# Final combine, layer norm and residual stage: pair sums all on the tensor engine, with the norms and residual adds redistributed over the Scalar, Vector and Pool engines

A Trainium2 kernel in raw Bass, reviewed for correctness before it was run.

## The reference

~~~python
import numpy as np
import jax
import jax.numpy as jnp
def _softmax(x, axis=-1):
    return jax.nn.softmax(x, axis=axis)
def _gelu(x):
    return jax.nn.gelu(x, approximate=True)
def _silu(x):
    return jax.nn.silu(x)
def _sigmoid(x):
    return jax.nn.sigmoid(x)
def _layernorm(x, axis=-1, eps=1e-05):
    m = jnp.mean(x, axis=axis, keepdims=True)
    v = jnp.var(x, axis=axis, keepdims=True)
    return (x - m) / jnp.sqrt(v + eps)
def _scatter_add(tgt, idx, src, axis=0):
    return tgt.at[idx].add(src)
def _segment_sum(src, seg, n):
    return jax.ops.segment_sum(src, seg, n)
kernel_name = 'mk_sandwich_d1_jaxref_r8_185eba'
def setup_inputs(seed: int=0):
    np.random.seed(seed)
    _w = jnp.asarray
    def _L0_attn_setup():
        import jax, jax.numpy as jnp
        import numpy as np
        import math
        EMBED = 128
        HEADS = 16
        HEAD_DIM = EMBED // HEADS
        HIDDEN = 512
        NUM_BUCKETS = 32
        MAX_DISTANCE = 128
        LN_EPS = 1e-06
        KQ_EPS = 1e-06
        def _rms_norm(xs, weight):
            xf = xs.astype(jnp.float32)
            var = jnp.mean(jnp.square(xf), axis=-1, keepdims=True)
            ys = xs * jax.lax.rsqrt(var + LN_EPS) * weight
            return ys.astype(xs.dtype)
        def _normalize_kq(kq):
            ss = jnp.sum(jnp.square(kq), axis=-1, keepdims=True)
            return kq * jax.lax.rsqrt(ss + KQ_EPS)
        def _rel_position_bucket(rp):
            rp = -jnp.minimum(rp, 0)
            max_exact = NUM_BUCKETS // 2
            is_small = rp < max_exact
            safe = jnp.maximum(rp, 1).astype(jnp.float32)
            large = max_exact + (jnp.log(safe / max_exact) / math.log(MAX_DISTANCE / max_exact) * (NUM_BUCKETS - max_exact)).astype(jnp.int32)
            large = jnp.minimum(large, NUM_BUCKETS - 1)
            return jnp.where(is_small, rp, large)
        key = jax.random.key(seed)
        ks = jax.random.split(key, 8)
        B, S = (2, 256)
        w = 0.02
        return {'x': jax.random.normal(ks[0], (B, S, EMBED), dtype=jnp.float32), 'ln1_w': jnp.ones((EMBED,), jnp.float32), 'Wq': jax.random.normal(ks[1], (EMBED, EMBED), jnp.float32) * w, 'Wk': jax.random.normal(ks[2], (EMBED, EMBED), jnp.float32) * w, 'Wv': jax.random.normal(ks[3], (EMBED, EMBED), jnp.float32) * w, 'rel_bias': jax.random.normal(ks[4], (NUM_BUCKETS, HEADS), jnp.float32) * w, 'scale': jnp.ones((HEADS,), jnp.float32), 'Wo': jax.random.normal(ks[5], (EMBED, EMBED), jnp.float32) * w, 'ln2_w': jnp.ones((EMBED,), jnp.float32), 'W1': jax.random.normal(ks[6], (EMBED, HIDDEN), jnp.float32) * w, 'W2': jax.random.normal(ks[7], (HIDDEN, EMBED), jnp.float32) * w}
    _L0_attn_in = _L0_attn_setup()
    def _L0_ffn_setup():
        import jax, jax.numpy as jnp
        import numpy as np
        H = 128
        I = 352
        E = 8
        TOP_K = 2
        def _moe(hidden_states, router_w, gate_w, up_w, down_w):
            B, S, Hd = hidden_states.shape
            x = hidden_states.reshape(-1, Hd)
            logits = x @ router_w.T
            probs = jax.nn.softmax(logits.astype(jnp.float32), axis=-1)
            top_w, top_idx = jax.lax.top_k(probs, TOP_K)
            top_w = top_w.astype(x.dtype)
            onehot = jax.nn.one_hot(top_idx, E, dtype=x.dtype)
            w_te = jnp.einsum('tk,tke->te', top_w, onehot)
            g = jnp.einsum('th,eih->tei', x, gate_w)
            u = jnp.einsum('th,eih->tei', x, up_w)
            h = jax.nn.silu(g) * u
            y = jnp.einsum('tei,ehi,te->th', h, down_w, w_te)
            return y.reshape(B, S, Hd)
        key = jax.random.key(seed)
        ks = jax.random.split(key, 5)
        s = 0.02
        return {'hidden_states': jax.random.normal(ks[0], (2, 128, H), dtype=jnp.float32), 'router_w': jax.random.normal(ks[1], (E, H), dtype=jnp.float32) * s, 'gate_w': jax.random.normal(ks[2], (E, I, H), dtype=jnp.float32) * s, 'up_w': jax.random.normal(ks[3], (E, I, H), dtype=jnp.float32) * s, 'down_w': jax.random.normal(ks[4], (E, H, I), dtype=jnp.float32) * s}
    _L0_ffn_in = _L0_ffn_setup()
    _d = {'L0_attn_x': _L0_attn_in['x'], 'L0_attn_ln1_w': _L0_attn_in['ln1_w'], 'L0_attn_Wq': _L0_attn_in['Wq'], 'L0_attn_Wk': _L0_attn_in['Wk'], 'L0_attn_Wv': _L0_attn_in['Wv'], 'L0_attn_rel_bias': _L0_attn_in['rel_bias'], 'L0_attn_scale': _L0_attn_in['scale'], 'L0_attn_Wo': _L0_attn_in['Wo'], 'L0_attn_ln2_w': _L0_attn_in['ln2_w'], 'L0_attn_W1': _L0_attn_in['W1'], 'L0_attn_W2': _L0_attn_in['W2'], 'L0_ffn_router_w': _L0_ffn_in['router_w'], 'L0_ffn_gate_w': _L0_ffn_in['gate_w'], 'L0_ffn_up_w': _L0_ffn_in['up_w'], 'L0_ffn_down_w': _L0_ffn_in['down_w']}
    _x0 = _d['L0_attn_x']
    _d['L0_attn_x'] = jax.random.normal(jax.random.fold_in(jax.random.key(seed), 1), (8, 512, 128), dtype=_x0.dtype)
    del _x0
    return _d
def reference(L0_attn_x, L0_attn_ln1_w, L0_attn_Wq, L0_attn_Wk, L0_attn_Wv, L0_attn_rel_bias, L0_attn_scale, L0_attn_Wo, L0_attn_ln2_w, L0_attn_W1, L0_attn_W2, L0_ffn_router_w, L0_ffn_gate_w, L0_ffn_up_w, L0_ffn_down_w):
    def _L0_attn_ref(x, ln1_w, Wq, Wk, Wv, rel_bias, scale, Wo, ln2_w, W1, W2):
        import jax, jax.numpy as jnp
        import numpy as np
        import math
        EMBED = 128
        HEADS = 16
        HEAD_DIM = EMBED // HEADS
        HIDDEN = 512
        NUM_BUCKETS = 32
        MAX_DISTANCE = 128
        LN_EPS = 1e-06
        KQ_EPS = 1e-06
        def _rms_norm(xs, weight):
            xf = xs.astype(jnp.float32)
            var = jnp.mean(jnp.square(xf), axis=-1, keepdims=True)
            ys = xs * jax.lax.rsqrt(var + LN_EPS) * weight
            return ys.astype(xs.dtype)
        def _normalize_kq(kq):
            ss = jnp.sum(jnp.square(kq), axis=-1, keepdims=True)
            return kq * jax.lax.rsqrt(ss + KQ_EPS)
        def _rel_position_bucket(rp):
            rp = -jnp.minimum(rp, 0)
            max_exact = NUM_BUCKETS // 2
            is_small = rp < max_exact
            safe = jnp.maximum(rp, 1).astype(jnp.float32)
            large = max_exact + (jnp.log(safe / max_exact) / math.log(MAX_DISTANCE / max_exact) * (NUM_BUCKETS - max_exact)).astype(jnp.int32)
            large = jnp.minimum(large, NUM_BUCKETS - 1)
            return jnp.where(is_small, rp, large)
        B, S, E = x.shape
        xn = _rms_norm(x, ln1_w)
        q = (xn @ Wq).reshape(B, S, HEADS, HEAD_DIM)
        k = (xn @ Wk).reshape(B, S, HEADS, HEAD_DIM)
        v = (xn @ Wv).reshape(B, S, HEADS, HEAD_DIM)
        q = _normalize_kq(q)
        k = _normalize_kq(k)
        pos = jnp.arange(S, dtype=jnp.int32)
        bucket = _rel_position_bucket(pos[None, :] - pos[:, None])
        bias = rel_bias[bucket]
        bias = jnp.transpose(bias, (2, 0, 1))[None]
        attn = jnp.einsum('bqhd,bkhd->bhqk', q, k) + bias
        attn = attn * scale[None, :, None, None]
        causal = pos[None, :] - pos[:, None] < 0
        attn = jnp.where(causal[None, None], attn, -1000000.0)
        attn = jax.nn.softmax(attn, axis=-1)
        y = jnp.einsum('bhqk,bkhd->bqhd', attn, v).reshape(B, S, E)
        y = y @ Wo + x
        z = _rms_norm(y, ln2_w)
        z = jax.nn.relu(z @ W1) @ W2
        return z + y
    def _L0_ffn_ref(hidden_states, router_w, gate_w, up_w, down_w):
        import jax, jax.numpy as jnp
        import numpy as np
        H = 128
        I = 352
        E = 8
        TOP_K = 2
        def _moe(hidden_states, router_w, gate_w, up_w, down_w):
            B, S, Hd = hidden_states.shape
            x = hidden_states.reshape(-1, Hd)
            logits = x @ router_w.T
            probs = jax.nn.softmax(logits.astype(jnp.float32), axis=-1)
            top_w, top_idx = jax.lax.top_k(probs, TOP_K)
            top_w = top_w.astype(x.dtype)
            onehot = jax.nn.one_hot(top_idx, E, dtype=x.dtype)
            w_te = jnp.einsum('tk,tke->te', top_w, onehot)
            g = jnp.einsum('th,eih->tei', x, gate_w)
            u = jnp.einsum('th,eih->tei', x, up_w)
            h = jax.nn.silu(g) * u
            y = jnp.einsum('tei,ehi,te->th', h, down_w, w_te)
            return y.reshape(B, S, Hd)
        return _moe(hidden_states, router_w, gate_w, up_w, down_w)
    x = L0_attn_x
    x = x + _layernorm(_L0_attn_ref(_layernorm(x, axis=-1), L0_attn_ln1_w, L0_attn_Wq, L0_attn_Wk, L0_attn_Wv, L0_attn_rel_bias, L0_attn_scale, L0_attn_Wo, L0_attn_ln2_w, L0_attn_W1, L0_attn_W2), axis=-1)
    x = x + _layernorm(_L0_ffn_ref(_layernorm(x, axis=-1), L0_ffn_router_w, L0_ffn_gate_w, L0_ffn_up_w, L0_ffn_down_w), axis=-1)
    return x
_drawn_inputs = setup_inputs
def setup_inputs(seed=0):
    import zlib
    import numpy as np
    out = dict(_drawn_inputs(seed))
    spreads = {'L0_attn_ln1_w': (1.0, 0.6), 'L0_attn_scale': (1.0, 0.6), 'L0_attn_ln2_w': (1.0, 0.6)}
    factors = {'L0_attn_Wq': 8.0,
     'L0_attn_Wk': 7.478,
     'L0_attn_Wv': 4.744,
     'L0_attn_rel_bias': 8.0,
     'L0_attn_Wo': 4.157}
    for name, (base, spread) in spreads.items():
        noise = np.random.default_rng([zlib.crc32(name.encode()), seed]).standard_normal(out[name].shape)
        drawn = base * np.exp(spread * noise) if base else spread * noise
        out[name] = jnp.asarray(drawn.astype(out[name].dtype))
    for name, factor in factors.items():
        out[name] = (out[name] * factor).astype(out[name].dtype)
    return out
~~~

## The kernel before

This version passed the check below.

Parts that the change does not touch are left out, as marked.

~~~python
from contextlib import ExitStack
import numpy as np
import concourse.bass as bass
from concourse import mybir
ALU = mybir.AluOpType
ACT = mybir.ActivationFunctionType
AX = mybir.AxisListType.X
F32 = mybir.dt.float32
BF16 = mybir.dt.bfloat16
I32 = mybir.dt.int32
P = 128
NEG = -1.0e30
RING = 16
INNER = 8
ROWS = 72
UNITS = 5
GROUPS = 4
NU = UNITS * GROUPS
LN_EPS = 1e-5
RMS_EPS = 1e-6
KQ_EPS = 1e-6
RSQRT_SEED = float(0x5F3759DF)
PE_AT = (dict(val=1, turn0=4, turn1=8, xt=-5, qk0=-4, qk1=-2, rx=3, logits=4, vsum=1, o0=3, o1=3, yt=5, wo=6, zt=7, h0=8, h1=9, h2=10, h3=10, ffn_a=12, ffn=13, count=6, peel00=5, peel01=6, peel10=9, peel11=10),
    dict(rx=0, logits=1, vsum=0, count=3, o0=1, o1=2, yt=3, wo=5, zt=6, h0=7, h1=7, h2=7, h3=7, ffn_a=8, ffn=8))
ACT_AT = (dict(val=2, seed=1, xt=-6, qk0=-5, qk1=-2, out0=12, out1=1, rx=2, rexp=6, yt=4, ysq=12, zt=7, h0=8, h1=9, h2=10, h3=10, xb2=3, part0=4, half0=4, last0=6, part1=8, half1=9, last1=10, xar=-7, xa=1),
    dict(out1=0, rx=0, xb2=2, rexp=3, yt=4, zt=6, ysq=6, h0=6, h1=6, h2=7, h3=7, xa=3))
DVE_AT = (dict(norm0=-3, norm1=1, norm2=1, lg=2, top2=3, top2b=3, vsum=0, o0=1, o1=1, wo=4, ffn=13, astat=13, place=5, place2=6, tab0=6, tab1=6, tab2=9, ln=16, xstat=16, xb=19),
    dict(lg=1, top2=1, top2b=2, vsum=0, place=3, place2=3, tab0=4, tab1=17, tab2=21, o0=1, o1=2, wo=5, ffn=8, astat=9, ln=12, xstat=13, xb=15))
POOL_AT = (dict(far=9, yroot=11, aroot=14, xroot=19, sc0=5, sc1=10, sc2=13, sc3=17, sc4=22, sc5=22, sc6=23, sc7=23),
    dict(yroot=6, aroot=9, xroot=13, sc0=3, sc1=4, sc2=4, sc3=5, sc4=5, sc5=6, sc6=7, sc7=8))
WEIGHTS_AT = (14, 3)
FIRST = 24
EARLY = 40
TABLE_AT = (0, 1, 2, 3, 6, 7)
PADS_AT = 32
STEPS = 16
M1_USES = ("rx", "logits", "vsum", "o0", "o1", "yt", "wo", "zt", "h0", "h1", "h2", "h3", "ffn", "count")
ROUTE_USES = ("rx", "logits", "count")
# ... lines 39 to 45 left out
def block_kernel(nc, x_d, ln1_d, wq_d, wk_d, wv_d, rel_d, scale_d, wo_d, ln2_d, w1_d, w2_d,
                 router_d, gate_d, up_d, down_d, out_d):
    NB, S, D = x_d.shape
    BUCKETS, H = rel_d.shape
    DH = D // H
    HID = w1_d.shape[1]
    E, I, _ = gate_d.shape
    T = S // P
    NT = NB * T
    NTOK = NB * S
    HC = HID // P
    IC = [(c * P, min(P, I - c * P)) for c in range((I + P - 1) // P)]
    REGION = NTOK + P
    DUMMY = E * REGION
    STILES = (2 * NTOK + E * (P - 1)) // P
    ROW = D + 2
    WEXP = 2 * I + len(IC) * P
    starts = bucket_starts(BUCKETS, 128)
    assert (S, D, DH, T, H) == (512, P, 8, 4, 16)
    UNUSED = STILES - 2 * NTOK // P
    LAST_ROW = DUMMY + (UNUSED - 1) * P
    assert UNUSED <= E
    slots_d = nc.dram_tensor("slots", [E * REGION + E * P, ROW], F32)
    pads_d = nc.dram_tensor("pads", [E * P, ROW], F32)
    ytok_d = nc.dram_tensor("ytok", [2 * NTOK + 2 * E * P, D], F32)
    parts_d = nc.dram_tensor("parts", [2, 2, 3, P, S], BF16)
    toe_d = nc.dram_tensor("toe", [H, 3 * P], F32)
    TW = 2 * P + 3 * P // 4
    assert starts[-1] <= P
    with ExitStack() as ctx:
        def sb(name, shape, dt=F32):
            return ctx.enter_context(nc.sbuf_tensor(name, shape, dt))
        def sem(name):
            return ctx.enter_context(nc.semaphore(name))
        X = sb("X", [P, NT, D])
        XA = sb("XA", [P, T, D])
        WALL0 = 22528
        arena = sb("arena", [P, WALL0 + E * WEXP])
        KS = arena[:, 0:4096].bitcast(BF16).rearrange("p (h t) -> p h t", h=H)
        QS = arena[:, 4096:8192].bitcast(BF16).rearrange("p (h t) -> p h t", h=H)
        TAB = arena[:, 8192:14336].rearrange("p (h c) -> p h c", h=H)
        V2 = [arena[:, at:at + 2048].rearrange("p (t c) -> p t c", t=T) for at in (WALL0, 14336)]
        V2F = [arena[:, at:at + 1024].rearrange("p (t c) -> p t c", t=2) for at in (WALL0 + 2048, 16384)]
        EB = [arena[:, 17408 + 1024 * u:17408 + 1024 * (u + 1)] for u in range(UNITS)]
        PP = arena[:, WALL0 + 3072:WALL0 + 4608].bitcast(BF16).rearrange("p (m c s) -> p m c s", m=2, c=3)
        QK = arena[:, WALL0 + 4608:WALL0 + 5632].rearrange("p (t c) -> p t c", t=T)
        SQ = arena[:, WALL0 + 5632:WALL0 + 6656].rearrange("p (t c) -> p t c", t=T)
        XAR = arena[:, WALL0 + 6656:WALL0 + 7168].rearrange("p (t c) -> p t c", t=T)
        XART = arena[:, WALL0 + 7168:WALL0 + 7680]
        WALL = arena[:, WALL0:WALL0 + E * WEXP]
        assert E * WEXP >= 7680
        WQKV = sb("WQKV", [P, 3 * D])
        WO = sb("WO", [P, D])
        W1 = sb("W1", [P, HID])
        W2 = sb("W2", [P, HC, D])
        RT = sb("RT", [P, E])
        LNW = sb("LNW", [P, 2])
        SCB = sb("SCB", [P, H])
        IDN = sb("IDN", [P, P])
        NIB = sb("NIB", [P, P], BF16)
        TRI = sb("TRI", [P, P])
        ONES = sb("ONES", [P, P])
        ST = sb("ST", [P, NT, 6])
        MV = sb("MV", [P, NT, 2])
        RSR = sb("RSR", [P, 2, NT])
        NM0 = sb("NM0", [P, 2, NT])
        NWA = sb("NWA", [P, P])
        NWB = sb("NWB", [P, P])
        NWC = sb("NWC", [P, P])
        XSUM = sb("XSUM", [P, NB])
        SS = sb("SS", [P, T * 2 * H])
        RSQ = sb("RSQ", [P, T * 2 * H])
        OS = sb("OS", [P, 2, S])
        RD = sb("RD", [P, T, H])
        YN = sb("YN", [P, T, D])
        YT = sb("YT", [P, S])
        Y = sb("Y", [P, T, D])
        VROW = sb("VROW", [1, D])
        ZT = sb("ZT", [P, S])
        H1T = sb("H1T", [P, HC, S])
        A = sb("A", [P, T, D])
        STP = sb("STP", [P, 2, T, 6])
        MVP = sb("MVP", [P, 2, T, 2])
        SSY = sb("SSY", [P, T])
        RZ = sb("RZ", [P, 4, T])
        NM = sb("NM", [P, 2, T])
        MH = sb("MH", [P, 2 * T])
        IDLE = sb("IDLE", [P, P])
        FEPS = sb("FEPS", [P, 1])
        FNW = sb("FNW", [P, 2, 2 * T])
        XBA = sb("XBA", [P, 2, T, 2, ROW])
        XB = [XBA[:, r] for r in range(2)]
        XBT = sb("XBT", [P, S])
        R = 2 * T
        LG = sb("LG", [P, R, E])
        LG2 = sb("LG2", [P, R, E])
        OH = sb("OH", [P, 2, R, E])
        EQ = sb("EQ", [P, R, E])
        REV = sb("REV", [P, R, E])
        MX = sb("MX", [P, 4, R])
        EX = sb("EX", [P, R, E + 1])
        MM = sb("MM", [P, R, E])
        TB = sb("TB", [P, E])
        POS = sb("POS", [P, R, E])
        PSEL = sb("PSEL", [P, 2, R, E])
        POSF = sb("POSF", [P, 2, R])
        IDX = [sb(f"IDX{r}", [P, 2, R], I32) for r in range(2)]
        PADI = sb("PADI", [P, E], I32)
        EROW = sb("EROW", [P, E])
        AE = sb("AE", [P, E + 1])
        NTE = sb("NTE", [P, E], I32)
        NTF = sb("NTF", [P, 4, E])
        SIO = sb("SIO", [P, STILES])
        SRF = sb("SRF", [P, 2, STILES])
        SRI = sb("SRI", [P, 2, STILES], I32)
        yw, ynw = (a[:, :, :].rearrange("p a b -> p (a b)") for a in (Y, YN))
        BR, CMR, RB = yw[0:H, 0:3 * P], yw[0:H, 3 * P:4 * P], ynw[0:H, 0:BUCKETS]
        CMW = yw[:, 3 * P:4 * P]
        GM, SCP = ynw[0:H, P:P + 1], ynw[0:H, P + 1:P + 2]
        h1w = H1T[:, :, :].rearrange("p a b -> p (a b)")
        TOE = h1w[:, 0:4 * TW].rearrange("p (h x) -> p h x", h=4)
        FLIP = h1w[:, 4 * TW:4 * TW + P]
        CF = sb("CF", [P, H])
        WRAW = OS[:, :, :].rearrange("p a b -> p (a b)")[:, 0:3 * D]
        W1R = OS[:, :, :].rearrange("p a b -> p (a b)")[:, 3 * D:3 * D + HID]
        SCM = sb("SCM", [P, 2, max(FIRST, EARLY - FIRST, STILES - EARLY), E])
        XGA = sb("XGA", [P, INNER * ROW])
        YSA = sb("YSA", [P, INNER * D])
        XGB = arena[:, 8192:8192 + (RING - INNER) * ROW]
        YSB = arena[:, 8192 + (RING - INNER) * ROW:8192 + (RING - INNER) * (ROW + D)]
        XG = [a[:, ROW * r:ROW * (r + 1)] for a, n in ((XGA, INNER), (XGB, RING - INNER)) for r in range(n)]
        YS = [a[:, D * r:D * (r + 1)] for a, n in ((YSA, INNER), (YSB, RING - INNER)) for r in range(n)]
        WSX = sb("WSX", [P, 3 * 512])
        WST = [a[:, 512 * k:512 * (k + 1)] for a, n in ((YSA, 2), (XGA, 2), (WSX, 3)) for k in range(n)]
        NST = len(WST)
        PADV = [a[:, 0:E * ROW].rearrange("p (e c) -> p e c", c=ROW) for a in (XGA, WSX)]
        NIC = len(IC)
        CHUNKS = [(P, 0, P * (NIC - 1)), (IC[-1][1], P * (NIC - 1), P * NIC)]
        WSEL = [arena[:, 2 * I * r:2 * I * (r + 1)] for r in range(4)]
        MOE0 = 4 * 2 * I
        XGT = [arena[:, MOE0 + P * r:MOE0 + P * (r + 1)] for r in range(2)]
        SGB = [arena[:, MOE0 + 2 * P + NIC * P * r:MOE0 + 2 * P + NIC * P * (r + 1)] for r in range(2)]
        HTB = [arena[:, MOE0 + 2 * P + NIC * P * (2 + r):MOE0 + 2 * P + NIC * P * (3 + r)] for r in range(2)]
        assert MOE0 + 2 * P + 4 * NIC * P <= 8192
        SC = ctx.enter_context(nc.psum_tensor("SC", [P, 2, 1024], F32))
        OA = ctx.enter_context(nc.psum_tensor("OA", [P, 512], F32))
        M0 = ctx.enter_context(nc.psum_tensor("M0", [P, 512], F32))
        M1S = [ctx.enter_context(nc.psum_tensor(f"M1{r}", [P, 512], F32)) for r in range(2)]
# ... lines 194 to 257 left out
        xt_full, xt_rdy = sem("xt_full"), sem("xt_rdy")
        wsel_rdy = sem("wsel_rdy")
        gate_full, up_full, sg_rdy, h_rdy = sem("gate_full"), sem("up_full"), sem("sg_rdy"), sem("h_rdy")
        y_full, ys_rdy = sem("y_full"), sem("ys_rdy")
        ys_out = [sem(f"ys_out{i}") for i in range(RING)]
        yt_in = [sem(f"yt_in{b}") for b in range(NB)]
        sum_full = sem("sum_full")
        f_stat, f_rstd, f_ln = sem("f_stat"), sem("f_rstd"), sem("f_ln")
        f_out = [sem("f_out0"), sem("f_out1")]
        f_seed, f_sum = sem("f_seed"), sem("f_sum")
        out_done = [sem("out_done0"), sem("out_done1")]
        assert EARLY * P <= 2 * (NTOK - 2 * S) - E * (P - 1)
        assert FIRST * P <= 2 * (NTOK - 4 * S) - E * (P - 1)
        block = ctx.enter_context(nc.Block())
        x_v = x_d.rearrange("b (i p) d -> p (b i) d", p=P)
        out_v = out_d.rearrange("b (i p) d -> p (b i) d", p=P)
        N_W, N_REL, N_W2 = 5, 3, 4
        HX = NT // 4
        HG = H // GROUPS
        USES0 = 6
        TABS = H * 3 * P // 512
        TAB_BANKS = [SC[:, k // 2, 512 * (k % 2):512 * (k % 2 + 1)] for k in range(4)] + [M1S[k % 2][:, :] for k in range(TABS - 4)]
        TABF = arena[:, 8192:8192 + H * 3 * P]
        def table_parts(k):
            at, parts = 512 * k, []
            while at < 512 * (k + 1):
                h, c = divmod(at, 3 * P)
                n = min(P if c < P else 3 * P - c, 512 * (k + 1) - at)
                parts.append((h, c, n, at - 512 * k))
                at += n
            return parts
        def uses(body):
            return sorted((k for k in M1_USES if (body % 2 and 3 <= body <= NB + 1 if k == "count" else
                                                  2 <= body <= NB + 1 if k in ROUTE_USES else 1 <= body <= NB)),
                          key=PE_AT[body >= NB].get)
        def use1(body, k):
            return sum(len(uses(c)) for c in range(body)) + uses(body).index(k)
        def bank1(body, k):
            return M1S[use1(body, k) % 2]
# ... lines 297 to 300 left out
        def drained(body, k):
            return free1(body, k), use1(body, k) // 2 + 1
        def due(v, b, n):
            c, r = divmod(NU * b + n - v, NU)
            return c + 1 if r == 0 else -1
        def col(g, j):
            return 8 * (g // 2) + 2 * j + g % 2
        FY = [arena[:, 1024 * r:1024 * (r + 1)].rearrange("p (k t d) -> p k t d", k=2, t=T) for r in range(NB)]
        SUMS = [SC[:, 0, 0:512], SC[:, 0, 512:1024], SC[:, 1, 0:512], SC[:, 1, 512:1024], M0[:, :], OA[:, :], M1S[0][:, :], M1S[1][:, :]]
        BY_POOL, BY_VECTOR = (1, 4), (7,)
        BY_TENSOR = [b for b in range(NB) if b not in BY_POOL + BY_VECTOR]
        OUT_POOL, OUT_VECTOR = (0, 1, 2, 4), (3, 7, 5, 6)
        assert len(SUMS) == NB
        def summed(b, t):
            return SUMS[b][:, P * t:P * (t + 1)] if b in BY_TENSOR else FY[b][:, 0, t, :]
        NBLK = E * I // P
        HIGH = NBLK - 8
        lots = []
        for m in range(2):
            lots += [[("gu", m, k) for k in range(n, n + 4)] for n in range(HIGH, NBLK, 4)]
        lots += [[("d", e, c) for c in range(len(IC))] for e in range(E - 3, E)]
        NHI = len(lots)
        for m in range(2):
            lots += [[("gu", m, k) for k in range(n, min(n + 4, HIGH))] for n in range(0, HIGH, 4)]
        lots += [[("d", e, c) for c in range(len(IC))] for e in range(E - 3)]
        NWT = len(lots)
        assert HIGH * P // I * WEXP >= 4608
# ... lines 328 to 337 left out
        def copy_lot(copy, i):
            todo = []
            for j, blk in enumerate(lots[i]):
                for k, c0, n, at in pieces(*blk):
                    if todo and todo[-1][0] == k and todo[-1][3] + todo[-1][2] == at:
                        todo[-1][2] += n
                    else:
                        todo.append([k, P * j + c0, n, at])
            for k, c0, n, at in todo:
# ... lines 347 to 360 left out
        def store(sp, b):
            if b in OUT_POOL:
                sp.wait_ge(f_out[1], OUT_POOL.index(b) + 1)
            else:
                sp.wait_ge(f_out[0], OUT_VECTOR.index(b) + 1)
            sp.dma_start(out_v[:, T * b:T * (b + 1), :], X[:, T * b:T * (b + 1), :]).then_inc(out_done[b % 2], 16)
        def takes(b, g):
# ... lines 368 to 371 left out
        def lots_at(b, n):
            u = NU * b + n
            first, second = NU * (NB - 2) + WEIGHTS_AT[0], NU * (NB - 1) + WEIGHTS_AT[1]
            i = u - first if u < first + NHI else u - second + NHI if u >= second else -1
            return [i] if 0 <= i < NWT else []
        def early_tile(b, n):
            return [n + STEPS * (b - NB)] if b >= NB else []
        def positions(b):
            return range(NU if b < NB else STEPS if b == NB else EARLY - STEPS)
        def weights_offset(eng, s):
            return eng.value_load(SRI[0:1, 1, s:s + 1], min_val=0, max_val=(E - 1) * WEXP)
        @block.sync
        def _(sp):
# ... lines 385 to 409 left out
            def stage(i):
                if i >= NST:
                    sp.wait_ge(wt_full, i - NST + 1)
                kind, a, c = lots[i][0]
                k = len(lots[i])
                if kind == "gu":
                    dst = WST[i % NST][:, 0:P * k].rearrange("p (n h) -> p n h", h=P)
                    sp.dma_start(dst, wrows[a][:, c:c + k, :]).then_inc(stg_in[i % NST], 16)
                else:
                    sp.dma_start(WST[i % NST][:, 0:I], down_d[a]).then_inc(stg_in[i % NST], 16)
            def stack(b):
# ... lines 421 to 440 left out
                for half in range(2):
# ... lines 442 to 446 left out
                    if b == 0 and half == 0:
                        rows(0, HG, kq_first)
                        rows(HG, HG, kq_in[0])
                    else:
                        rows(2 * HG * half, 2 * HG, kq_in[half])
            stack(0)
# ... lines 453 to 486 left out
                sp.wait_ge(scattered[r], 16 * NT)
            sp.wait_ge(pad_out, 16 * E)
            for s in range(EARLY, STILES):
                load(s, s % RING, s // RING)
            for r in range(RING):
                sp.wait_ge(ys_out[r], 16 * len(range(r, STILES, RING)))
            yt_v = ytok_d.ap()[0:2 * NTOK, :].rearrange("(b p k t) d -> b p (k t d)", p=P, k=2, t=T)
            for b in range(NB):
                sp.dma_start(FY[b].rearrange("p k t d -> p (k t d)"), yt_v[b]).then_inc(yt_in[b], 16)
            for b in (0, 1, 3, 2, 4, 7, 5, 6):
                store(sp, b)
            for r in range(2):
                sp.wait_ge(out_done[r], 16 * NB // 2)
        @block.tensor
        def _(pe):
            def take0(b, k):
                if USES0 * b + k > 0:
                    pe.wait_ge(m0_free, USES0 * b + k)
            def take1(body, k):
                if use1(body, k) > 1:
                    pe.wait_ge(free1(body, k), use1(body, k) // 2)
            def turn4(bank, src):
                for t in range(T):
                    mm = pe.transpose(bank[:, P * t:P * (t + 1)], src[:, t, :], IDN[:, :])
                return mm
            def keep_busy(n, bank=M1S[1]):
                for _ in range(n):
                    pe.matmul(bank[:, 0:2 * P], IDN[:, :], IDN[:, :].unsqueeze(1).broadcast_to([P, 2, P]), start=True, stop=True)
# ... lines 515 to 549 left out
            def table_rows(k, i):
# ... lines 551 to 554 left out
                h, c, n, at = parts[i]
                x = c if c < P else c - P
                for j in range(4):
                    mm = pe.matmul(TAB_BANKS[k][32 * j:32 * j + 32, at:at + n], FLIP[:, 32 * (h // 4):32 * (h // 4) + 32],
                                   TOE[:, h % 4, 96 - 32 * j + x:96 - 32 * j + x + n],
                                   start=False, stop=i == len(parts) - 1, skip_group_check=True)
                if i == len(parts) - 1:
                    mm.then_inc(tab_full, 1)
            def peel(b, m, k):
# ... lines 564 to 567 left out
            def scores(b, n):
# ... lines 569 to 573 left out
                if b == 0 and n == 0:
                    pe.wait_ge(kq_first, 16 * 6)
                elif u == 0 and (g % 2 == 0 or b == 0 and g == 1):
                    pe.wait_ge(kq_in[g // 2], 16 * 6 * (b + 1))
                s = SC[:, n % 2, :]
                if u < 2:
                    for i in range(2):
                        h = HG * g + 2 * u + i
                        mm = pe.matmul(s[:, 512 * i:512 * i + 512], KS[0:ROWS, h, 0:P], QS[0:ROWS, h, :], start=True, stop=True)
                elif u < 4:
                    for i in range(2):
                        h = HG * g + 2 * (u - 2) + i
# ... lines 586 to 723 left out
            def early(s):
                if s == 0:
# ... lines 726 to 729 left out
                    pe.transpose(M0[:, 0:P], XG[0][:, 0:D], IDN[:, :]).then_inc(xt_full, 1)
                    keep_busy(8, SC[:, 1, :])
                if s == 1:
                    pe.wait_ge(o_out, 2 * NB)
# ... lines 734 to 736 left out
            pe.wait_ge(const_rdy, 1)
            keep_busy(9, OA)
            pre_xt(0)
            keep_busy(2, OA)
            for i in range(2):
                pre_qk(0, i)
                keep_busy(2, OA)
            pre_val(0)
            keep_busy(9, OA)
            far_bias()
            pre_turn(0, 0)
# ... lines 748 to 772 left out
            PRE = PE_AT[0]
            for b in range(NB + 2):
                at = PE_AT[b >= NB]
                for n in positions(b):
# ... lines 777 to 779 left out
                    if b == 0 and n in TABLE_AT:
                        k = TABS // 2 + TABLE_AT.index(n)
                        pe.wait_ge(tab_exp, k - 1)
                        table_max(k)
                        for i in range(3):
                            table_rows(k, i)
                    if b == NB and n == 0:
                        early(0)
                    before = (b, g - 1) if g else (b - 1, GROUPS - 1)
                    if 0 <= before[0] < NB and (b < NB or before[0] == NB - 1 and b == NB and g == 0):
                        if u == 1 and b < NB or n == 0 and b == NB:
# ... lines 791 to 812 left out
                            on_m1(b, k)
                    for i in lots_at(b, n):
                        weights(i)
                    for s in early_tile(b, n):
                        if s > 0:
                            early(s)
            pe.wait_ge(table_rdy, 3)
            for s in range(EARLY, STILES + 1):
                step(s, s % RING, s // RING)
            keep_busy(14)
            for b in BY_TENSOR:
                pe.wait_ge(yt_in[b], 16)
                for k in range(2):
                    mm = pe.matmul(SUMS[b], IDN[:, :], FY[b][:, k, :, :].rearrange("p t d -> p (t d)"), start=k == 0, stop=k == 1)
                mm.then_inc(sum_full, 1)
        @block.scalar
        def _(act):
            def exp_unit(b, n):
                u = n % UNITS
                act.wait_ge(qk_done, NU * b + n + 1)
# ... lines 833 to 863 left out
            def x_seeds(k):
                n0, n1 = (0, T) if k == 0 else (T, NT)
                var = NWC[:, 0:2 * (n1 - n0)].rearrange("p (r n) -> p r n", r=2)
                act.wait_ge(var_rdy, k + 1)
                act.activation(RSR[:, :, n0:n1], var, ACT.Ln).then_inc(rseed_rdy, 1)
                act.wait_ge(rseed_rdy, 2 * k + 1)
                act.activation(RSR[:, :, n0:n1], RSR[:, :, n0:n1], ACT.Exp, scale=-0.5).then_inc(rseed_rdy, 1)
            def norm(dst, b, r):
                for t in range(T):
                    i = T * b + t
                    ins = act.activation(dst[:, t, :], X[:, i, :], ACT.Identity, bias=NM0[:, r, i:i + 1], scale=RSR[:, r, i:i + 1])
                return ins
            def xar(b):
                act.wait_ge(st_rdy, min(b, 1) + 1)
                if b > 0:
                    act.wait_ge(m0_full, USES0 * (b - 1) + 1)
                norm(XAR, b, 1).then_inc(xar_rdy, 1)
            def xa(b):
                if b > 0:
                    act.wait_ge(*drained(b, "wo"))
                norm(XA, b, 0).then_inc(xa_rdy, 1)
            def first_part(b, m):
                act.wait_ge(m0_full, USES0 * b + 5 + m)
# ... lines 887 to 926 left out
            PRE = ACT_AT[0]
# ... lines 928 to 950 left out
            for b in range(NB + 2):
                at = ACT_AT[b >= NB]
                for n in positions(b):
# ... lines 954 to 965 left out
                    if b == 0 and n in TABLE_AT:
                        exp_table(TABS // 2 + TABLE_AT.index(n))
                    if 1 <= due(PRE["seed"], b, n) < NB:
                        root_seeds(due(PRE["seed"], b, n))
# ... lines 970 to 1013 left out
            act.preload_act_table_set("natural_log_exp_and_others")
            def final_seeds(q):
                y = RSR[:, 0, 2 * T * q:2 * T * (q + 1)]
                act.wait_ge(f_stat, 2 * q + 2)
                act.activation(y, MV[:, 2 * T * q:2 * T * (q + 1), 1], ACT.Ln, bias=FEPS[:, 0:1]).then_inc(f_seed, 1)
                act.wait_ge(f_seed, 2 * q + 1)
                act.activation(y, y, ACT.Exp, scale=-0.5).then_inc(f_seed, 1)
            def final_norm(b):
                act.wait_ge(f_rstd, b // 2 + 1)
                for t in range(T):
                    i = T * b + t
                    ins = act.activation(FY[b][:, 0, t, :], summed(b, t), ACT.Identity, bias=NM0[:, 0, i:i + 1],
                                         scale=RSR[:, 0, i:i + 1])
                ins.then_inc(f_ln, 1)
            final_seeds(0)
            final_norm(0)
            final_seeds(1)
            final_norm(1)
            final_norm(2)
            final_seeds(2)
            final_norm(3)
            final_norm(4)
            final_seeds(3)
            final_norm(5)
            final_norm(6)
        @block.vector
        def _(dve):
            steps = [0]
            def link(ins):
                steps[0] += 1
                ins.then_inc(dve_step, 1)
                dve.wait_ge(dve_step, steps[0])
            def bc(ap, shape):
                return ap.unsqueeze(len(shape) - 1).broadcast_to(shape)
            def x_moments(i0, i1):
                for i in range(i0, i1):
                    last = dve.bn_stats(ST[:, i, :], X[:, i, :])
                link(last)
                for i in range(i0, i1):
                    last = dve.bn_aggr(MV[:, i, :], ST[:, i, :])
                link(last)
            def x_variances(i0, i1):
                n, var = i1 - i0, MV[:, i0:i1, 1]
                dve.tensor_scalar(NWC[:, 0:n], var, LN_EPS, None, ALU.add)
                dve.tensor_scalar(NWC[:, n:2 * n], var, 1.0 + RMS_EPS, LN_EPS * RMS_EPS, ALU.mult, ALU.add).then_inc(var_rdy, 1)
            def x_roots(k, i0, i1):
                n = i1 - i0
                dve.wait_ge(rseed_rdy, 2 * k + 2)
                y, a, u = RSR[:, :, i0:i1], *(w[:, 0:2 * n].rearrange("p (r n) -> p r n", r=2) for w in (NWC, NWA))
                link(dve.tensor_tensor(u, y, y, ALU.mult))
                link(dve.scalar_tensor_tensor(u, u, -0.5, a, ALU.mult, ALU.mult))
                link(dve.scalar_tensor_tensor(y, u, 1.5, y, ALU.add, ALU.mult))
                dve.scalar_tensor_tensor(NM0[:, :, i0:i1], MV[:, i0:i1, 0].unsqueeze(1).broadcast_to([P, 2, n]), -1.0, y,
                                         ALU.mult, ALU.mult).then_inc(st_rdy, 1)
            dve.wait_ge(x_in[0], 16)
# ... lines 1069 to 1090 left out
            link(dve.tensor_reduce(GM[:, :], BR[:, P + 1:3 * P], AX, ALU.max))
            link(dve.tensor_scalar(BR[:, P + 1:3 * P], BR[:, P + 1:3 * P], GM[:, 0:1], None, ALU.subtract))
            dve.memset(CMR[:, 0:1], 0.0)
            link(dve.tensor_tensor_scan(CMR[:, 1:P], BR[:, P + 1:2 * P], BR[:, P + 1:2 * P], NEG, ALU.max, ALU.max))
# ... lines 1095 to 1116 left out
            def mul(b, n):
                g, u = divmod(n, UNITS)
                heads = slice(col(g, 0), col(g, 3) + 1, 2)
                if u < 2:
                    mul_first(dve, g, u).then_inc(mul_dve, 1)
                elif u == 2:
                    for i in mul_mid(dve, g, 0):
                        i.then_inc(mul_dve, 1)
                elif u == 4:
                    e = EB[4].rearrange("p (j c) -> p j c", j=4)
                    dve.tensor_tensor(e, e, TAB[:, heads, P:3 * P], ALU.mult).then_inc(mul_dve, 1)
# ... lines 1128 to 1178 left out
            def second_best(b):
                top(b, 1)
                dve.tensor_tensor(MM[:, :, :], OH[:, 0], OH[:, 1], ALU.add).then_inc(route_m, 1)
                dve.tensor_tensor(EX[:, :, 0:E], LG[:, :, :], bc(MX[:, 0, :], [P, R, E]), ALU.subtract)
                dve.tensor_tensor(EX[:, :, E], MX[:, 1, :], MX[:, 0, :], ALU.subtract).then_inc(route_d, 1)
            def shares(b):
                q = b // 2
# ... lines 1186 to 1244 left out
            def select(s):
                if s in (FIRST, EARLY):
                    dve.wait_ge(table_rdy, 2 if s == FIRST else 3)
                dve.tensor_copy(WSEL[s % 4], WALL[:, bass.ds(weights_offset(dve, s), 2 * I)]).then_inc(wsel_rdy, 1)
            def step(s, r):
# ... lines 1250 to 1273 left out
            PRE = DVE_AT[0]
            if PRE["norm0"] < 0:
                norm_sums(1)
            for b in range(NB + 2):
                at = DVE_AT[b >= NB]
                for n in positions(b):
# ... lines 1280 to 1328 left out
                    if 1 <= b <= NB:
# ... lines 1330 to 1337 left out
                        if n == at["ln"]:
                            dve.wait_ge(a_rstd, c + 1)
                            for t in range(T):
                                last = dve.tensor_scalar(A[:, t, :], A[:, t, :], MVP[:, 0, t, 0:1], RZ[:, 1, t:t + 1],
                                                         ALU.subtract, ALU.mult)
                            link(last)
                        if n == at["xstat"] + (b == NB - 1):
                            x1 = X[:, T * c:T * (c + 1), :]
                            link(dve.tensor_tensor(x1, x1, A[:, :, :], ALU.add))
                            stats(x1, 1, x1_stat)
                        if n == at["xb"]:
                            dve.wait_ge(x1_rstd, c + 1)
                            if c >= 2:
                                dve.wait_ge(scattered[c % 2], 16 * 2 * T * (c // 2))
                            for t in range(T):
                                last = dve.tensor_scalar(XB[c % 2][:, t, 0, 0:D], X[:, T * c + t, :], MVP[:, 1, t, 0:1],
                                                         RZ[:, 2, t:t + 1], ALU.subtract, ALU.mult)
                            last.then_inc(xb_rdy, 1)
                    for s in early_tile(b, n):
                        if s > 0:
                            step(s, s % RING)
            for s in range(EARLY, STILES):
                step(s, s % RING)
            def residual(b):
                dve.wait_ge(f_ln, b + 1)
                x1 = X[:, T * b:T * (b + 1), :]
                dve.tensor_tensor(x1, x1, FY[b][:, 0], ALU.add).then_inc(f_out[0], 1)
            def add_pair(b):
                dve.wait_ge(yt_in[b], 16)
                link(dve.tensor_tensor(FY[b][:, 0], FY[b][:, 0], FY[b][:, 1], ALU.add))
            def moments(b):
                if b in BY_TENSOR:
                    dve.wait_ge(sum_full, BY_TENSOR.index(b) + 1)
                elif b in BY_POOL:
                    dve.wait_ge(f_sum, BY_POOL.index(b) + 1)
                for t in range(T):
                    last = dve.bn_stats(ST[:, T * b + t, :], summed(b, t))
                link(last)
                for t in range(T):
                    last = dve.bn_aggr(MV[:, T * b + t, :], ST[:, T * b + t, :])
                last.then_inc(f_stat, 1)
            for b in range(NB - 2):
                moments(b)
            add_pair(NB - 1)
            moments(NB - 2)
            moments(NB - 1)
            residual(OUT_VECTOR[0])
            pair = slice(T * (NB - 2), T * NB)
            y, a, u = RSR[:, 0, pair], NWC[:, 0:2 * T], NWA[:, 0:2 * T]
            dve.wait_ge(f_stat, NB)
            link(dve.tensor_scalar(a, MV[:, pair, 1], LN_EPS, None, ALU.add))
            dve.wait_ge(f_seed, NB)
            link(dve.tensor_tensor(u, y, y, ALU.mult))
            link(dve.scalar_tensor_tensor(u, u, -0.5, a, ALU.mult, ALU.mult))
            link(dve.scalar_tensor_tensor(y, u, 1.5, y, ALU.add, ALU.mult))
            dve.scalar_tensor_tensor(NM0[:, 0, pair], MV[:, pair, 0], -1.0, y, ALU.mult, ALU.mult).then_inc(f_rstd, 1)
            for t in range(T):
                i = T * (NB - 1) + t
                last = dve.tensor_scalar(FY[NB - 1][:, 0, t, :], FY[NB - 1][:, 0, t, :], MV[:, i, 0:1], RSR[:, 0, i:i + 1],
                                         ALU.subtract, ALU.mult)
            link(last)
            x1 = X[:, T * (NB - 1):T * NB, :]
            dve.tensor_tensor(x1, x1, FY[NB - 1][:, 0], ALU.add).then_inc(f_out[0], 1)
            for b in OUT_VECTOR[2:]:
                residual(b)
        @block.gpsimd
        def _(pool):
            steps = [0]
            def link(ins):
                steps[0] += 1
                ins.then_inc(pool_step, 1)
                pool.wait_ge(pool_step, steps[0])
            pool.memset(IDN[:, :], 0.0)
            pool.memset(TRI[:, :], 1.0)
# ... lines 1412 to 1479 left out
            PRE = POOL_AT[0]
            for b in range(NB + 2):
                at = POOL_AT[b >= NB]
                for n in positions(b):
                    g, u = divmod(n, UNITS)
                    if b < NB and (u == 3 or u == 1 and not takes(b, g)):
                        pool.wait_ge(exp_done, NU * b + n + 1)
                        if b == 0 and n == NU // 2 + 1:
                            pool.wait_ge(tab_rdy, 2)
                        if u == 1:
                            mul_first(pool, g, 1).then_inc(mul_pool, 1)
                        else:
                            for i in mul_mid(pool, g, 1):
                                i.then_inc(mul_pool, 1)
# ... lines 1494 to 1508 left out
                            for k in range(2 * T):
                                if n + NU * (b - body) == POOL_AT[body >= NB][f"sc{k}"]:
                                    scatter(body - 3 + k // T, k % T)
                    for s in early_tile(b, n):
                        if s >= 1:
                            put(s - 1, (s - 1) % RING)
            for s in range(EARLY - 1, STILES):
                put(s, s % RING)
            def residual(b):
                pool.wait_ge(f_ln, b + 1)
                x1 = X[:, T * b:T * (b + 1), :]
                pool.tensor_tensor(x1, x1, FY[b][:, 0], ALU.add).then_inc(f_out[1], 1)
            def add_pair(b):
                pool.wait_ge(yt_in[b], 16)
                pool.tensor_tensor(FY[b][:, 0], FY[b][:, 0], FY[b][:, 1], ALU.add).then_inc(f_sum, 1)
            def final_root(q):
                pair = slice(2 * T * q, 2 * T * (q + 1))
                y, nm = RSR[:, 0, pair], NM0[:, 0, pair]
                h, u = FNW[:, 0, :], FNW[:, 1, :]
                pool.wait_ge(f_stat, 2 * q + 2)
                pool.tensor_scalar(nm, MV[:, pair, 0], -1.0, None, ALU.mult)
                pool.tensor_scalar(h, MV[:, pair, 1], -0.5, -0.5 * LN_EPS, ALU.mult, ALU.add)
                pool.wait_ge(f_seed, 2 * q + 2)
                link(pool.tensor_tensor(u, y, y, ALU.mult))
                link(pool.tensor_tensor(u, u, h, ALU.mult))
                link(pool.tensor_scalar(u, u, 1.5, None, ALU.add))
                link(pool.tensor_tensor(y, y, u, ALU.mult))
                pool.tensor_tensor(nm, nm, y, ALU.mult).then_inc(f_rstd, 1)
            add_pair(BY_POOL[0])
            final_root(0)
            add_pair(BY_POOL[1])
            final_root(1)
            residual(OUT_POOL[0])
            final_root(2)
            for b in OUT_POOL[1:]:
                residual(b)
_INS = ['L0_attn_x', 'L0_attn_ln1_w', 'L0_attn_Wq', 'L0_attn_Wk', 'L0_attn_Wv', 'L0_attn_rel_bias', 'L0_attn_scale',
        'L0_attn_Wo', 'L0_attn_ln2_w', 'L0_attn_W1', 'L0_attn_W2', 'L0_ffn_router_w', 'L0_ffn_gate_w', 'L0_ffn_up_w',
        'L0_ffn_down_w']
def kernel(**inputs):
# ... lines 1549 to 1552 left out
    for name in _INS:
        a = np.ascontiguousarray(inputs[name])
        arrays[f"in_{name}"] = a
        args.append(nc.dram_tensor(f"in_{name}", a.shape, mybir.dt.from_np(a.dtype), kind="ExternalInput").ap())
    x = inputs['L0_attn_x']
    out = nc.dram_tensor("out", x.shape, mybir.dt.from_np(np.dtype(x.dtype)), kind="ExternalOutput")
# ... lines 1559 to 1562 left out
~~~

## The change

The closing stage adds the two expert outputs of each token, normalises the sum and adds it to the residual. All eight pair sums now go through identity matmuls into the eight PSUM banks, so Vector and Pool no longer do pair additions. The Scalar engine normalises batches 0, 1, 2, 3, 4 and 6, Vector normalises 7 and 5, and Pool takes the residual adds of batches 0 to 4. The square-root seeds are issued earlier and the stores are reordered, to shorten the tail.

~~~diff
--- before.py
+++ after.py
@@ -263,9 +263,9 @@
         yt_in = [sem(f"yt_in{b}") for b in range(NB)]
         sum_full = sem("sum_full")
         f_stat, f_rstd, f_ln = sem("f_stat"), sem("f_rstd"), sem("f_ln")
         f_out = [sem("f_out0"), sem("f_out1")]
-        f_seed, f_sum = sem("f_seed"), sem("f_sum")
+        f_seed = sem("f_seed")
         out_done = [sem("out_done0"), sem("out_done1")]
         assert EARLY * P <= 2 * (NTOK - 2 * S) - E * (P - 1)
         assert FIRST * P <= 2 * (NTOK - 4 * S) - E * (P - 1)
         block = ctx.enter_context(nc.Block())
@@ -306,14 +306,13 @@
         def col(g, j):
             return 8 * (g // 2) + 2 * j + g % 2
         FY = [arena[:, 1024 * r:1024 * (r + 1)].rearrange("p (k t d) -> p k t d", k=2, t=T) for r in range(NB)]
         SUMS = [SC[:, 0, 0:512], SC[:, 0, 512:1024], SC[:, 1, 0:512], SC[:, 1, 512:1024], M0[:, :], OA[:, :], M1S[0][:, :], M1S[1][:, :]]
-        BY_POOL, BY_VECTOR = (1, 4), (7,)
-        BY_TENSOR = [b for b in range(NB) if b not in BY_POOL + BY_VECTOR]
-        OUT_POOL, OUT_VECTOR = (0, 1, 2, 4), (3, 7, 5, 6)
+        NORM_SCALAR = (0, 1, 2, 3, 4, 6)
+        OUT_POOL, OUT_VECTOR = (0, 1, 2, 3, 4), (7, 5, 6)
         assert len(SUMS) == NB
         def summed(b, t):
-            return SUMS[b][:, P * t:P * (t + 1)] if b in BY_TENSOR else FY[b][:, 0, t, :]
+            return SUMS[b][:, P * t:P * (t + 1)]
         NBLK = E * I // P
         HIGH = NBLK - 8
         lots = []
         for m in range(2):
@@ -492,9 +491,9 @@
                 sp.wait_ge(ys_out[r], 16 * len(range(r, STILES, RING)))
             yt_v = ytok_d.ap()[0:2 * NTOK, :].rearrange("(b p k t) d -> b p (k t d)", p=P, k=2, t=T)
             for b in range(NB):
                 sp.dma_start(FY[b].rearrange("p k t d -> p (k t d)"), yt_v[b]).then_inc(yt_in[b], 16)
-            for b in (0, 1, 3, 2, 4, 7, 5, 6):
+            for b in (0, 1, 2, 7, 3, 4, 5, 6):
                 store(sp, b)
             for r in range(2):
                 sp.wait_ge(out_done[r], 16 * NB // 2)
         @block.tensor
@@ -818,10 +817,10 @@
                             early(s)
             pe.wait_ge(table_rdy, 3)
             for s in range(EARLY, STILES + 1):
                 step(s, s % RING, s // RING)
-            keep_busy(14)
-            for b in BY_TENSOR:
+            keep_busy(19)
+            for b in range(NB):
                 pe.wait_ge(yt_in[b], 16)
                 for k in range(2):
                     mm = pe.matmul(SUMS[b], IDN[:, :], FY[b][:, k, :, :].rearrange("p t d -> p (t d)"), start=k == 0, stop=k == 1)
                 mm.then_inc(sum_full, 1)
@@ -1028,14 +1027,13 @@
             final_seeds(0)
             final_norm(0)
             final_seeds(1)
             final_norm(1)
+            final_seeds(2)
             final_norm(2)
-            final_seeds(2)
+            final_seeds(3)
             final_norm(3)
             final_norm(4)
-            final_seeds(3)
-            final_norm(5)
             final_norm(6)
         @block.vector
         def _(dve):
             steps = [0]
@@ -1357,32 +1355,27 @@
                         if s > 0:
                             step(s, s % RING)
             for s in range(EARLY, STILES):
                 step(s, s % RING)
-            def residual(b):
-                dve.wait_ge(f_ln, b + 1)
-                x1 = X[:, T * b:T * (b + 1), :]
-                dve.tensor_tensor(x1, x1, FY[b][:, 0], ALU.add).then_inc(f_out[0], 1)
-            def add_pair(b):
-                dve.wait_ge(yt_in[b], 16)
-                link(dve.tensor_tensor(FY[b][:, 0], FY[b][:, 0], FY[b][:, 1], ALU.add))
             def moments(b):
-                if b in BY_TENSOR:
-                    dve.wait_ge(sum_full, BY_TENSOR.index(b) + 1)
-                elif b in BY_POOL:
-                    dve.wait_ge(f_sum, BY_POOL.index(b) + 1)
+                dve.wait_ge(sum_full, b + 1)
                 for t in range(T):
                     last = dve.bn_stats(ST[:, T * b + t, :], summed(b, t))
                 link(last)
                 for t in range(T):
                     last = dve.bn_aggr(MV[:, T * b + t, :], ST[:, T * b + t, :])
                 last.then_inc(f_stat, 1)
-            for b in range(NB - 2):
+            def add_norm(b):
+                x1 = X[:, T * b:T * (b + 1), :]
+                dve.tensor_tensor(x1, x1, FY[b][:, 0], ALU.add).then_inc(f_out[0], 1)
+            def norm(b):
+                for t in range(T):
+                    i = T * b + t
+                    last = dve.tensor_scalar(FY[b][:, 0, t, :], summed(b, t), MV[:, i, 0:1], RSR[:, 0, i:i + 1],
+                                             ALU.subtract, ALU.mult)
+                link(last)
+            for b in range(NB):
                 moments(b)
-            add_pair(NB - 1)
-            moments(NB - 2)
-            moments(NB - 1)
-            residual(OUT_VECTOR[0])
             pair = slice(T * (NB - 2), T * NB)
             y, a, u = RSR[:, 0, pair], NWC[:, 0:2 * T], NWA[:, 0:2 * T]
             dve.wait_ge(f_stat, NB)
             link(dve.tensor_scalar(a, MV[:, pair, 1], LN_EPS, None, ALU.add))
@@ -1390,17 +1383,15 @@
             link(dve.tensor_tensor(u, y, y, ALU.mult))
             link(dve.scalar_tensor_tensor(u, u, -0.5, a, ALU.mult, ALU.mult))
             link(dve.scalar_tensor_tensor(y, u, 1.5, y, ALU.add, ALU.mult))
             dve.scalar_tensor_tensor(NM0[:, 0, pair], MV[:, pair, 0], -1.0, y, ALU.mult, ALU.mult).then_inc(f_rstd, 1)
-            for t in range(T):
-                i = T * (NB - 1) + t
-                last = dve.tensor_scalar(FY[NB - 1][:, 0, t, :], FY[NB - 1][:, 0, t, :], MV[:, i, 0:1], RSR[:, 0, i:i + 1],
-                                         ALU.subtract, ALU.mult)
-            link(last)
-            x1 = X[:, T * (NB - 1):T * NB, :]
-            dve.tensor_tensor(x1, x1, FY[NB - 1][:, 0], ALU.add).then_inc(f_out[0], 1)
-            for b in OUT_VECTOR[2:]:
-                residual(b)
+            norm(NB - 1)
+            add_norm(NB - 1)
+            dve.wait_ge(f_rstd, 3)
+            norm(NB - 3)
+            add_norm(NB - 3)
+            dve.wait_ge(f_ln, len(NORM_SCALAR))
+            add_norm(NB - 2)
         @block.gpsimd
         def _(pool):
             steps = [0]
             def link(ins):
@@ -1514,14 +1505,11 @@
                             put(s - 1, (s - 1) % RING)
             for s in range(EARLY - 1, STILES):
                 put(s, s % RING)
             def residual(b):
-                pool.wait_ge(f_ln, b + 1)
+                pool.wait_ge(f_ln, NORM_SCALAR.index(b) + 1)
                 x1 = X[:, T * b:T * (b + 1), :]
                 pool.tensor_tensor(x1, x1, FY[b][:, 0], ALU.add).then_inc(f_out[1], 1)
-            def add_pair(b):
-                pool.wait_ge(yt_in[b], 16)
-                pool.tensor_tensor(FY[b][:, 0], FY[b][:, 0], FY[b][:, 1], ALU.add).then_inc(f_sum, 1)
             def final_root(q):
                 pair = slice(2 * T * q, 2 * T * (q + 1))
                 y, nm = RSR[:, 0, pair], NM0[:, 0, pair]
                 h, u = FNW[:, 0, :], FNW[:, 1, :]
@@ -1533,11 +1521,9 @@
                 link(pool.tensor_tensor(u, u, h, ALU.mult))
                 link(pool.tensor_scalar(u, u, 1.5, None, ALU.add))
                 link(pool.tensor_tensor(y, y, u, ALU.mult))
                 pool.tensor_tensor(nm, nm, y, ALU.mult).then_inc(f_rstd, 1)
-            add_pair(BY_POOL[0])
             final_root(0)
-            add_pair(BY_POOL[1])
             final_root(1)
             residual(OUT_POOL[0])
             final_root(2)
             for b in OUT_POOL[1:]:
~~~

## The check

The check is the build for the chip, then a run in the instruction-level simulator with its race detector on. The run must end, and the outputs must be finite and agree with the reference within bounds. The ways it can end:

A. it passes
B. a data race: two accesses to the same memory (SBUF, PSUM or DRAM) that nothing orders, a PSUM bank conflict among them
C. a semaphore race: a wait that different increments can meet, or an increment or clear that is not ordered with a wait and can change what the wait sees
D. deadlock or hang: instructions wait on each other for ever, whether the build finds the cycle, the simulator stops, or the run times out
E. NaN or inf turns up in an output or on the way
F. wrong values: finite, but they differ from the reference by more than the check allows
G. a read of memory that was never written or still holds another tile's data, or an access out of bounds
H. the build refuses the kernel: no space, an operand or instruction that the hardware rules do not allow, or a check of the builder such as low-precision accumulation
I. the chip stops the program with an error

## The review, before the run

**Riskiest: `f_rstd`, which two engines increment.** Pool adds one in each of `final_root(0)`, `final_root(1)` and `final_root(2)`. Vector adds one after its own chain for batches 6 and 7. The total is 4, and a wait for 3 is meant to say that root 2 (batches 4 and 5) is done. That holds only if Vector's increment comes after all three of Pool's.

In the old code it did. The Scalar order was `final_norm(4)`, which waits for `f_rstd` >= 3, and then `final_seeds(3)`. Vector's chain needs `dve.wait_ge(f_seed, NB)`, that is 8, which only `final_seeds(3)` completes. So Vector's increment followed root 2.

The new Scalar order is seeds 0, norm 0, norm 1 after seeds 1, seeds 2, norm 2, seeds 3, norm 3, norm 4, norm 6. Before `final_seeds(3)` the strongest `f_rstd` wait is norm 2's, for 2//2+1 = 2. That covers roots 0 and 1 only. `f_stat` comes from Vector alone, and no wait on Vector's path names root 2. On Pool, root 2 sits behind `residual(OUT_POOL[0])`, and nothing on it waits for Vector's increment. The two increments are unordered.

Two waits suffer:
- `final_norm(4)` waits for `f_rstd` >= 3. Roots 0 and 1 plus Vector's increment meet it, as do roots 0, 1 and 2. In the first case it reads `RSR` and `NM0` columns 16 to 19 before Pool has finished them.
- `dve.wait_ge(f_rstd, 3)` stands after Vector's own increment. Roots 0 and 1 are already ordered before that, so the value is at least 3 on arrival and the wait holds back nothing. `norm(NB - 3)` then reads `RSR[:, 0, 20:24]`, which root 2 writes.

The timing is close. After root 1, Pool runs a 512-column add and five small dependent steps. Scalar and Vector run four activations, two seed activations and four small operations. The values may come out right in a given run, but no semaphore ensures it. Waiting for 4 would repair the Vector wait. `final_norm(4)` could be repaired by a separate semaphore per producer, or by seeds 3 placed after it again.

**PSUM banks.** `SUMS` names eight different banks. PE writes them only after `yt_in[b]`. Those loads follow all the `ys_out` waits, so the expert PSUM reads are behind them. `keep_busy(19)` writes `M1S[1]`, as before with 14. `SUMS[7]` in that bank follows in PE order. Safe.

**Bank sharing among readers.** Scalar reads a bank only after `f_rstd`, hence after Vector's statistics of it. Vector norms read banks 7 and 5, which Scalar never reads here. Safe.

**`sum_full`.** Eight increments in batch order match `dve.wait_ge(sum_full, b + 1)`. Safe.

**`f_stat` and `f_seed`.** Each reaches 8. Waits of 2q+2 keep their meaning because each has one producer. Safe.

**`f_ln`.** Six increments in `NORM_SCALAR` order. Pool's index waits and Vector's wait for 6 agree. Safe.

**`f_out` and stores.** Vector finishes 7, 5, 6 and Pool 0 to 4, matching `OUT_VECTOR` and `OUT_POOL`. Each `out_done` gets four stores. Safe.

**FY overwritten in place.** `FY[b][:, 0]` is written after the statistics, so after PE has read both halves. `link(last)` orders norm before add on Vector. Safe.

**Deadlock.** Root 2 needs `f_ln` >= 1, `f_stat` >= 6 and `f_seed` >= 6, all reachable without it. No cycle.

**Operands and numerics.** Each Vector norm has one PSUM tensor input and fp32 scalars. The fp32 identity sum was already used for five batches. Fine.

Least trust: `f_rstd` at value 3. A detector could name the exposed `RSR` read as a data race instead, but the ambiguous semaphore wait is the root and should be met first.

A 7%, B 17%, C 71%, D 1%, E 0.5%, F 2%, G 0.5%, H 0.5%, I 0.5%.

Forecast: C.

## The result

The version failed with a semaphore race.

~~~text
SemaphoreRace: DVE (I-12033) increments semaphore 234:f_rstd from 3 to 4 and is not ordered after Activation (I-9224)'s wait for it >= 3, which can be met by Pool (I-13132) (incremented it to 3) and also by this update: on hardware the wait may pass after either.
~~~

## The repair

A later version passed the same check. Against the failing version:

~~~diff
--- before.py
+++ after.py
@@ -258,19 +258,19 @@
         xt_full, xt_rdy = sem("xt_full"), sem("xt_rdy")
         wsel_rdy = sem("wsel_rdy")
         gate_full, up_full, sg_rdy, h_rdy = sem("gate_full"), sem("up_full"), sem("sg_rdy"), sem("h_rdy")
         y_full, ys_rdy = sem("y_full"), sem("ys_rdy")
         ys_out = [sem(f"ys_out{i}") for i in range(RING)]
         yt_in = [sem(f"yt_in{b}") for b in range(NB)]
         sum_full = sem("sum_full")
         f_stat, f_rstd, f_ln = sem("f_stat"), sem("f_rstd"), sem("f_ln")
         f_out = [sem("f_out0"), sem("f_out1")]
-        f_seed = sem("f_seed")
+        f_seed, f_last = sem("f_seed"), sem("f_last")
         out_done = [sem("out_done0"), sem("out_done1")]
         assert EARLY * P <= 2 * (NTOK - 2 * S) - E * (P - 1)
         assert FIRST * P <= 2 * (NTOK - 4 * S) - E * (P - 1)
         block = ctx.enter_context(nc.Block())
         x_v = x_d.rearrange("b (i p) d -> p (b i) d", p=P)
         out_v = out_d.rearrange("b (i p) d -> p (b i) d", p=P)
         N_W, N_REL, N_W2 = 5, 3, 4
         HX = NT // 4
         HG = H // GROUPS
@@ -1012,19 +1012,22 @@
                 step(s, s % RING)
             act.preload_act_table_set("natural_log_exp_and_others")
             def final_seeds(q):
                 y = RSR[:, 0, 2 * T * q:2 * T * (q + 1)]
                 act.wait_ge(f_stat, 2 * q + 2)
                 act.activation(y, MV[:, 2 * T * q:2 * T * (q + 1), 1], ACT.Ln, bias=FEPS[:, 0:1]).then_inc(f_seed, 1)
                 act.wait_ge(f_seed, 2 * q + 1)
                 act.activation(y, y, ACT.Exp, scale=-0.5).then_inc(f_seed, 1)
             def final_norm(b):
-                act.wait_ge(f_rstd, b // 2 + 1)
+                if b < NB - 2:
+                    act.wait_ge(f_rstd, b // 2 + 1)
+                else:
+                    act.wait_ge(f_last, 1)
                 for t in range(T):
                     i = T * b + t
                     ins = act.activation(FY[b][:, 0, t, :], summed(b, t), ACT.Identity, bias=NM0[:, 0, i:i + 1],
                                          scale=RSR[:, 0, i:i + 1])
                 ins.then_inc(f_ln, 1)
             final_seeds(0)
             final_norm(0)
             final_seeds(1)
             final_norm(1)
@@ -1377,19 +1380,20 @@
                 moments(b)
             pair = slice(T * (NB - 2), T * NB)
             y, a, u = RSR[:, 0, pair], NWC[:, 0:2 * T], NWA[:, 0:2 * T]
             dve.wait_ge(f_stat, NB)
             link(dve.tensor_scalar(a, MV[:, pair, 1], LN_EPS, None, ALU.add))
             dve.wait_ge(f_seed, NB)
             link(dve.tensor_tensor(u, y, y, ALU.mult))
             link(dve.scalar_tensor_tensor(u, u, -0.5, a, ALU.mult, ALU.mult))
             link(dve.scalar_tensor_tensor(y, u, 1.5, y, ALU.add, ALU.mult))
-            dve.scalar_tensor_tensor(NM0[:, 0, pair], MV[:, pair, 0], -1.0, y, ALU.mult, ALU.mult).then_inc(f_rstd, 1)
+            dve.scalar_tensor_tensor(NM0[:, 0, pair], MV[:, pair, 0], -1.0, y, ALU.mult, ALU.mult).then_inc(f_last, 1)
+            dve.wait_ge(f_last, 1)
             norm(NB - 1)
             add_norm(NB - 1)
             dve.wait_ge(f_rstd, 3)
             norm(NB - 3)
             add_norm(NB - 3)
             dve.wait_ge(f_ln, len(NORM_SCALAR))
             add_norm(NB - 2)
         @block.gpsimd
         def _(pool):
~~~

## Which parts matter

Each of these was run through the same check:

- only the part of the repair at lines 267 to 267 (from `f_seed = sem("f_seed")`) of the failing version: failed with a semaphore race, as before
- the repair without its part at lines 1021 to 1021 (from `act.wait_ge(f_rstd, b // 2 + 1)`) of the failing version: deadlocked ("DeadlockException: Deadlock detected! / simulate(): machine quiescent with 10 timeline(s) still parked — deadlock: /   core 0 I-12049: parked on SemWait { wait: SyncWait { sync_type: semaphore, id: 235, ant_name: Some("f_ln"), wait_mode: sem_ge_imm, wait_value: Some(6), wait_reg: None }, receive_overhead_ns: 7 }")
- the repair without its part at lines 1386 to 1386 (from `dve.scalar_tensor_tensor(NM0[:, 0, pair], MV[:, pair, 0], -1.0, y, ALU`) of the failing version: failed with a semaphore race, as before

## Why

The fault is that `f_rstd` has two producers, that nothing orders Vector's increment against Pool's third, and that two waits for 3 rely on that order.

Pool adds one at the end of each `final_root(q)` for q = 0, 1 and 2, through `pool.tensor_tensor(nm, nm, y, ALU.mult).then_inc(f_rstd, 1)`. Vector adds one for batches 6 and 7, on its `NM0[:, 0, pair]` write. A wait for 3 should mean that root 2, batches 4 and 5, is done.

On Scalar, `act.wait_ge(f_rstd, b // 2 + 1)` gives waits of 1, 1, 2, 2, 3 and 4 for batches 0, 1, 2, 3, 4 and 6. The only Scalar wait for 3 is in `final_norm(4)`, so that is the Activation wait in the message.

Vector's increment follows `dve.wait_ge(f_seed, NB)`. Two increments per `final_seeds` make 8 only after `final_seeds(3)`.

- **Before the change:** `final_norm(4)` preceded `final_seeds(3)`. Vector's increment therefore came after Scalar's first wait for 3, in `final_norm(4)`, and only Pool could meet that wait.
- **After the change:** `final_seeds(3)` precedes `final_norm(3)` and `final_norm(4)`. The last `f_rstd` wait before it is `final_norm(2)`'s, for 2. Vector's increment is thus ordered after roots 0 and 1 only.

Root 2's increment and Vector's can now land in either order, and either can be the third. In the simulated run Pool made it 3 and Vector made it 4. The checker objects that Vector's update could also have met the wait.

Vector's own `dve.wait_ge(f_rstd, 3)` has the same weakness. It follows Vector's increment and roots 0 and 1, so the value is already at least 3, and the wait says nothing about root 2. The message names only the Scalar wait. Whether this one would be reported alone is not run.

**The repair.** Vector's increment moves to a new semaphore, `f_last`. `f_rstd` then has Pool as its only producer, so 3 means root 2 for both waits. `final_norm(6)`, which needs Vector's result, waits for `f_last`. This cures the ordering and does not merely silence the check.

The runs of parts agree:
- Declaring `f_last` alone fails as before, since nothing uses it.
- Without the change at line 1386, Vector still increments `f_rstd`, and the semaphore race returns.
- Without the change at line 1021, no race is reported but the kernel deadlocks. Scalar's last call, `final_norm(6)`, waits for `f_rstd` >= 4, while Pool supplies only three. Vector's last wait, `dve.wait_ge(f_ln, len(NORM_SCALAR))`, for 6, needs the increment at the end of that call. The printed wait on `f_ln` for 6 is this one, as Pool waits for at most 5. It is a count that cannot be reached, not a cycle.

So the producer move removes the race, and the consumer change keeps the count reachable.

The added `dve.wait_ge(f_last, 1)` on Vector appears unnecessary for `norm(NB - 1)`. That function reads `SUMS`, `MV` and `RSR`, and the `RSR` write is already linked; it does not read the `NM0` just written. The repair without that one line was not run.

The tensor-engine sums, the store order and `keep_busy(19)` have nothing to do with the fault, since none of them increments `f_rstd` or changes the order between its two producers. Putting `final_seeds(3)` back after `final_norm(4)` should also restore the order; not run.

## On a chip

It could do harm: by the Trainium skill's "Trainium Architecture — The Big Picture", engines run independently and synchronise only through semaphores, so Scalar could pass at 3 before root 2 is done. By the code, batch 4 could then be normalised with an unrefined `RSR` or an `NM0` that root 2 has not finished, and batch 5 on Vector with an unrefined `RSR`. No chip run is shown, and in the simulated run Pool's increment came third as intended.

## The review in hindsight

The review was right. The deciding step was to take the wait for Scalar's seeds that gates Vector's increment, `dve.wait_ge(f_seed, NB)`, and compare where its last producer, `final_seeds(3)`, stood in Scalar's order before and after the change. From "Before `final_seeds(3)` the strongest `f_rstd` wait is norm 2's, for 2//2+1 = 2" it followed that both increments could be the third. The tool's message names the Scalar wait for 3, which the review had placed in `final_norm(4)`, with Pool and Vector as the two updates.

It also saw that Vector's own wait for 3 holds back nothing. It named a separate semaphore per producer as a remedy, which is the form the later version took. Its caution that "The values may come out right in a given run" fits the message, in which Pool did reach 3 first.

## What to carry to other kernels

When a change reorders calls on one engine, list every semaphore with more than one producer. For each wait below the final count, check which producers can supply that count. The order between producers may rest on a call position in a third engine's stream, as it did here on `final_seeds(3)` following `final_norm(4)`. When one producer is moved to its own semaphore, recount every wait on the old one: the run without the consumer change waited for a fourth increment that no longer existed.
